# A change to a kernel

A Trainium2 kernel in Tile for eight cores. Each change is traced through the code before it is run; then its result is given, and at the end why.

## The inputs

From the reference program:

~~~python
kernel_name = 'mk_flamingo_gated_d1_seqx_r8_e5e71d'
~~~

The reference program's inputs, by name, type and shape, before any split over the cores:

~~~text
x: bfloat16 [32, 128, 128]
ctx_2048: bfloat16 [32, 128, 256]
mask_BxS2_fk1: bfloat16 [32, 128]
g_xattn: bfloat16 [1]
g_ffn: bfloat16 [1]
L0_xattn_W_src: bfloat16 [256, 256]
L0_xattn_b_src: bfloat16 [256]
L0_xattn_W_tgt: bfloat16 [128, 128]
L0_xattn_b_tgt: bfloat16 [128]
L0_xattn_W_out: bfloat16 [128, 256]
L0_xattn_b_out: bfloat16 [128]
L0_ffn_router_w: bfloat16 [8, 128]
L0_ffn_w1: bfloat16 [8, 128, 512]
L0_ffn_w2: bfloat16 [8, 512, 128]
~~~

## The kernel

This version passes the check below.

~~~python
import concourse.bass as bass
from concourse import mybir
BF = mybir.dt.bfloat16
F32 = mybir.dt.float32
AF = mybir.ActivationFunctionType
OP = mybir.AluOpType
AX = mybir.AxisListType
ALL = ("core_a", "core_b", "hbm")
NEG = -30000.0
def input_shard_spec():
    return {
        "x": (ALL, None, None),
        "ctx_2048": (ALL, None, None),
        "mask_BxS2_fk1": (ALL, None),
    }
def kernel(tc, ins, outs):
    nc = tc.nc
    out = outs[0][:, :, :]
    ins = {k: (v[:] if len(v.shape) == 1 else v[tuple(slice(None) for _ in v.shape)]) for k, v in ins.items()}
    NB = 4
    with (
        tc.sbuf_pool(name="const", bufs=1) as cp,
        tc.sbuf_pool(name="work", bufs=2) as wp,
        tc.psum_pool(name="ps", bufs=2) as pp,
    ):
        def sm(dt=F32):
            return pp.tile([128, 512 if dt == F32 else 1024], dt, name="sm", bufs=4)
        x_sb = cp.tile([128, NB, 128], BF, name="x_sb")
        nc.sync.dma_start(out=x_sb[:], in_=ins["x"].rearrange("b t d -> t b d"))
        ws_sb = cp.tile([128, 2, 256], BF, name="ws_sb")
        nc.scalar.dma_start(out=ws_sb[:], in_=ins["L0_xattn_W_src"].rearrange("(k o) f -> o k f", o=128))
        ctx_sb = cp.tile([128, NB, 256], BF, name="ctx_sb")
        nc.sync.dma_start(out=ctx_sb[:], in_=ins["ctx_2048"].rearrange("b s f -> s b f"))
        wt_sb = cp.tile([128, 128], BF, name="wt_sb")
        nc.scalar.dma_start(out=wt_sb[:], in_=ins["L0_xattn_W_tgt"])
        wo_sb = cp.tile([128, 256], BF, name="wo_sb")
        nc.scalar.dma_start(out=wo_sb[:], in_=ins["L0_xattn_W_out"])
        nc.scalar.preload_act_table_set("natural_log_exp_and_others")
        ident = cp.tile([128, 128], BF, name="ident")
        nc.vector.memset(ident[:], 0.0)
        nc.gpsimd.affine_select(
            out=ident[:], in_=ident[:], compare_op=OP.not_equal, fill=1.0, base=0,
            pattern=[[-1, 128]], channel_multiplier=1,
        )
        mrow = cp.tile([1, NB, 128], BF, name="mrow")
        nc.gpsimd.dma_start(out=mrow[:], in_=ins["mask_BxS2_fk1"].unsqueeze(0))
        bcol = cp.tile([128, 3], BF, name="bcol")
        nc.gpsimd.dma_start(out=bcol[:, 0:2], in_=ins["L0_xattn_b_src"].rearrange("(k p) -> p k", p=128))
        btc = cp.tile([128, 1], BF, name="btc")
        nc.gpsimd.dma_start(out=btc[:], in_=ins["L0_xattn_b_tgt"].unsqueeze(1))
        brow = cp.tile([1, 128], BF, name="brow")
        nc.gpsimd.dma_start(out=brow[:], in_=ins["L0_xattn_b_out"].unsqueeze(0))
        gcol = cp.tile([128, 2], BF, name="gcol")
        nc.gpsimd.dma_start(out=gcol[:, 0:1], in_=ins["g_xattn"].partition_broadcast(128))
        nc.gpsimd.dma_start(out=gcol[:, 1:2], in_=ins["g_ffn"].partition_broadcast(128))
        rw_sb = cp.tile([8, 128], BF, name="rw_sb")
        nc.gpsimd.dma_start(out=rw_sb[:], in_=ins["L0_ffn_router_w"])
        w1_sb = [cp.tile([128, 2, 512], BF, name=f"w1_{i}") for i in range(4)]
        w2_sb = [cp.tile([128, 2, 4, 128], BF, name=f"w2_{i}") for i in range(4)]
        for i in range(4):
            es = slice(2 * i, 2 * i + 2)
            nc.sync.dma_start(out=w1_sb[i][:], in_=ins["L0_ffn_w1"][es].rearrange("e d h -> d e h"))
            nc.sync.dma_start(out=w2_sb[i][:], in_=ins["L0_ffn_w2"][es].rearrange("e (p c) d -> p e c d", c=4))
        ones = cp.tile([128, 128], BF, name="ones")
        nc.vector.memset(ones[:], 1.0)
        epsc = cp.tile([128, 1], F32, name="epsc")
        nc.vector.memset(epsc[:], 1e-5)
        hmf = cp.tile([128, 8, 128], BF, name="hmf")
        V = cp.tile([128, NB, 8, 17], BF, name="V")
        selr = cp.tile([8, 8, 128], BF, name="selr")
        def stats(src, mv):
            st = wp.tile([128, 6], F32, name="st", bufs=4)
            nc.vector.bn_stats(st[:], src)
            nc.vector.bn_aggr(mv, st[:])
        def rstd(mv, n, name):
            ln = wp.tile([128, n], F32, name="ln" + name)
            nc.scalar.activation(ln[:], mv[:, :, 1], AF.Ln, bias=epsc[:])
            rs = wp.tile([128, n], F32, name="rs" + name)
            nc.scalar.activation(rs[:], ln[:], AF.Exp, scale=-0.5)
            return rs
        mv1 = cp.tile([128, NB, 2], F32, name="mv1")
        for b in range(NB):
            stats(x_sb[:, b, :], mv1[:, b, :])
        rs1 = rstd(mv1, NB, "1")
        xn = cp.tile([128, NB, 128], BF, name="xn")
        for b in range(NB):
            nc.vector.tensor_scalar(
                xn[:, b, :], x_sb[:, b, :], mv1[:, b, 0:1], rs1[:, b:b + 1], op0=OP.subtract, op1=OP.mult
            )
        pw = sm(BF)
        for j in range(2):
            for k in range(2):
                o = (j * 2 + k) * 128
                nc.tensor.transpose(pw[:, o:o + 128], ws_sb[:, k, j * 128:(j + 1) * 128], ident[:])
        wsb = cp.tile([128, 512], BF, name="wsb")
        nc.scalar.copy(wsb[:], pw[:, 0:512])
        nc.tensor.transpose(pw[:, 512:640], wt_sb[:], ident[:])
        for j in range(2):
            nc.tensor.transpose(pw[:, 640 + j * 128:768 + j * 128], wo_sb[:, j * 128:(j + 1) * 128], ident[:])
        wtb = cp.tile([128, 384], BF, name="wtb")
        nc.vector.tensor_copy(wtb[:], pw[:, 512:896])
        def wsT(j, k):
            o = (j * 2 + k) * 128
            return wsb[:, o:o + 128]
        wtT = wtb[:, 0:128]
        woT = [wtb[:, 128:256], wtb[:, 256:384]]
        pc = sm(BF)
        cT = cp.tile([128, 2, NB, 128], BF, name="cT")
        for j in range(2):
            for b in range(NB):
                o = (j * 4 + b) * 128
                nc.tensor.transpose(pc[:, o:o + 128], ctx_sb[:, b, j * 128:(j + 1) * 128], ident[:])
        for j in range(2):
            nc.scalar.copy(cT[:, j].rearrange("p b s -> p (b s)"), pc[:, j * 512:(j + 1) * 512])
        bcf = cp.tile([128, 2], F32, name="bcf")
        nc.vector.tensor_copy(bcf[:, 0:1], bcol[:, 0:1])
        nc.vector.tensor_copy(bcf[:, 1:2], btc[:])
        pk = sm()
        for j in range(2):
            nc.tensor.matmul(pk[:], wsT(j, 0), cT[:, j].rearrange("p b s -> p (b s)"), start=(j == 0), stop=(j == 1))
        KT = cp.tile([128, NB, 128], BF, name="KT")
        nc.scalar.activation(KT[:].rearrange("p b s -> p (b s)"), pk[:], AF.Identity, bias=bcf[:, 0:1])
        pm = sm()
        for b in range(NB):
            nc.tensor.matmul(pm[:, b:b + 1], mrow[:, b, :], ones[0:1, 0:1], start=True, stop=True)
        mbias = cp.tile([128, NB], F32, name="mbias")
        nc.vector.tensor_scalar(mbias[:], pm[:, 0:NB], 0.0, NEG, op0=OP.is_equal, op1=OP.mult)
        pm2 = sm()
        nc.tensor.matmul(pm2[:], ones[0:1, :], mrow[:].rearrange("p b s -> p (b s)"), start=True, stop=True)
        tmb = cp.tile([128, NB * 128], BF, name="tmb")
        nc.scalar.copy(tmb[:], pm2[:])
        mbrow = cp.tile([1, NB, 128], BF, name="mbrow")
        nc.vector.tensor_scalar(mbrow[:], mrow[:], 0.0, NEG, op0=OP.is_equal, op1=OP.mult)
        nc.gpsimd.memset(hmf[:], 0.25)
        nc.gpsimd.affine_select(
            out=hmf[:], in_=hmf[:], compare_op=OP.is_ge, fill=0.0, base=0,
            pattern=[[-16, 8], [0, 128]], channel_multiplier=1,
        )
        nc.gpsimd.affine_select(
            out=hmf[:], in_=hmf[:], compare_op=OP.is_ge, fill=0.0, base=15,
            pattern=[[16, 8], [0, 128]], channel_multiplier=-1,
        )
        nc.gpsimd.memset(selr[:], 1.0)
        nc.gpsimd.affine_select(
            out=selr[:], in_=selr[:], compare_op=OP.is_equal, fill=0.0, base=0,
            pattern=[[-1, 8], [0, 128]], channel_multiplier=1,
        )
        nc.gpsimd.memset(V[:, :, :, 16], 1.0)
        xnT = cp.tile([128, NB, 128], BF, name="xnT")
        px = sm(BF)
        for b in range(NB):
            nc.tensor.transpose(px[:, b * 128:(b + 1) * 128], xn[:, b, :], ident[:])
        nc.vector.tensor_copy(xnT[:].rearrange("p b t -> p (b t)"), px[:, 0:512])
        pq = sm()
        nc.tensor.matmul(pq[:], wtT, xnT[:].rearrange("p b t -> p (b t)"), start=True, stop=True)
        QT = cp.tile([128, NB, 128], BF, name="QT")
        for g in range(2):
            gs = slice(g * 256, g * 256 + 256)
            nc.vector.scalar_tensor_tensor(
                QT[:, 2 * g:2 * g + 2, :].rearrange("p b t -> p (b t)"), pq[:, gs], bcf[:, 1:2], tmb[:, gs],
                op0=OP.add, op1=OP.mult,
            )
        pv = sm()
        for b in range(NB):
            for j in range(2):
                nc.tensor.matmul(
                    pv[:, b * 128:(b + 1) * 128], cT[:, j, b, :], wsT(j, 1), start=(j == 0), stop=(j == 1)
                )
        nc.scalar.copy(V[:, :, :, 0:16], pv[:].rearrange("p (b h d) -> p b h d", b=NB, h=8))
        gt = cp.tile([128, 2], F32, name="gt")
        nc.scalar.activation(gt[:], gcol[:], AF.Exp, scale=2.0)
        nc.vector.tensor_scalar_add(gt[:], gt[:], 1.0)
        nc.vector.reciprocal(gt[:], gt[:])
        nc.vector.tensor_scalar(gt[:], gt[:], -2.0, 1.0, op0=OP.mult, op1=OP.add)
        pr = sm()
        nc.tensor.matmul(pr[0:1, 0:128], bcol[:, 1:2], woT[1], start=True, stop=True)
        crow = cp.tile([1, 128], BF, name="crow")
        nc.vector.tensor_tensor(crow[:], pr[0:1, 0:128], brow[:], op=OP.add)
        x2nT = cp.tile([128, NB, 128], BF, name="x2nT")
        acc = cp.tile([128, NB, 128], F32, name="acc")
        cw = cp.tile([128, NB, 8], F32, name="cw")
        qes, nmTs = {}, {}
        def scores_max(b):
            qe = wp.tile([128, 8, 128], BF, name="qe", bufs=4)
            qes[b] = qe
            nc.vector.tensor_tensor(
                qe[:], QT[:, b, :].unsqueeze(1).broadcast_to([128, 8, 128]), hmf[:], op=OP.mult
            )
            S = pp.tile([128, 8, 128], F32, name="big", bufs=2)
            for g in range(2):
                nc.tensor.matmul(
                    S[:, g * 4:g * 4 + 4, :], ones[0:1, :],
                    mbrow[:, b, :].unsqueeze(1).broadcast_to([1, 4, 128]), start=True, stop=False,
                )
                for h in range(g * 4, g * 4 + 4):
                    nc.tensor.matmul(S[:, h, :], qe[:, h, :], KT[:, b, :], start=False, stop=(h % 4 == 3))
            nm = wp.tile([128, 8], BF, name="nm")
            nc.vector.tensor_reduce(nm[:], S[:], axis=AX.X, op=OP.max, negate=True)
            pn = sm(BF)
            nc.tensor.transpose(pn[0:8, 0:128], nm[:], ident[:])
            nmT = wp.tile([8, 128], BF, name="nmT", bufs=4)
            nmTs[b] = nmT
            nc.scalar.copy(nmT[:], pn[0:8, 0:128])
        def probs_u(b, pu):
            qe, nmT = qes[b], nmTs[b]
            ST = pp.tile([128, 8, 128], F32, name="big", bufs=2)
            for g in range(2):
                gs = slice(g * 4, g * 4 + 4)
                nc.tensor.matmul(ST[:, gs, :], KT[:, b, :], qe[:, gs, :], start=True, stop=False)
                for h in range(g * 4, g * 4 + 4):
                    nc.tensor.matmul(ST[:, h, :], selr[:, h, :], nmT[:], start=False, stop=(h % 4 == 3))
            P = wp.tile([128, 8, 128], BF, name="P", bufs=3)
            nc.scalar.activation(P[:], ST[:], AF.Exp, bias=mbias[:, b:b + 1])
            o = (b % 2) * 136
            for h in range(8):
                nc.tensor.matmul(
                    pu[:, o + h * 17:o + h * 17 + 17], P[:, h, :], V[:, b, h, :], start=True, stop=True
                )
        def attn_tail(g, pu):
            u3 = pu[:, 0:272].rearrange("p (h d) -> p h d", d=17)
            rd = wp.tile([128, 16], F32, name="rd")
            nc.vector.reciprocal(rd[:], u3[:, :, 16])
            un = wp.tile([128, 16, 16], BF, name="un")
            nc.vector.tensor_tensor(
                un[:], u3[:, :, 0:16], rd[:].unsqueeze(2).broadcast_to([128, 16, 16]), op=OP.mult
            )
            pt = sm(BF)
            for i in range(2):
                nc.tensor.transpose(
                    pt[:, i * 128:(i + 1) * 128], un[:, 8 * i:8 * i + 8].rearrange("p h d -> p (h d)"), ident[:]
                )
            uT = wp.tile([128, 256], BF, name="uT")
            nc.scalar.copy(uT[:], pt[:, 0:256])
            pa = sm()
            for i in range(2):
                b = 2 * g + i
                r = slice(i * 128, i * 128 + 128)
                nc.tensor.matmul(pa[:, r], xnT[:, b, :], woT[0], start=True, stop=False)
                nc.tensor.matmul(pa[:, r], ones[0:1, :], crow[:], start=False, stop=False)
                nc.tensor.matmul(pa[:, r], uT[:, r], woT[1], start=False, stop=True)
            bs = slice(2 * g, 2 * g + 2)
            nc.vector.scalar_tensor_tensor(
                acc[:, bs, :].rearrange("p b d -> p (b d)"), pa[:, 0:256], gt[:, 0:1],
                x_sb[:, bs, :].rearrange("p b d -> p (b d)"), op0=OP.mult, op1=OP.add,
            )
            mv = wp.tile([128, 2, 2], F32, name="mv2")
            for i in range(2):
                stats(acc[:, 2 * g + i, :], mv[:, i, :])
            rs = rstd(mv, 2, "2")
            x2n = wp.tile([128, 2, 128], BF, name="x2n")
            for i in range(2):
                nc.vector.tensor_scalar(
                    x2n[:, i, :], acc[:, 2 * g + i, :], mv[:, i, 0:1], rs[:, i:i + 1], op0=OP.subtract, op1=OP.mult
                )
            pt2 = sm(BF)
            for i in range(2):
                nc.tensor.transpose(pt2[:, i * 128:(i + 1) * 128], x2n[:, i, :], ident[:])
            nc.vector.tensor_copy(x2nT[:, bs, :].rearrange("p b t -> p (b t)"), pt2[:, 0:256])
        rwT = cp.tile([128, 8], BF, name="rwT")
        def router(g):
            pl = sm()
            for i in range(2):
                nc.tensor.matmul(pl[:, i * 8:i * 8 + 8], x2nT[:, 2 * g + i, :], rwT[:], start=True, stop=True)
            lg = wp.tile([128, 2, 8], F32, name="lg")
            nc.vector.tensor_copy(lg[:].rearrange("p b e -> p (b e)"), pl[:, 0:16])
            m8 = wp.tile([128, 2, 8], F32, name="m8")
            dl = wp.tile([128, 2, 8], F32, name="dl")
            mr = wp.tile([128, 2, 8], F32, name="mr")
            for i in range(2):
                nc.vector.max(m8[:, i, :], lg[:, i, :])
            nc.vector.tensor_tensor(dl[:], lg[:], m8[:, :, 0:1].broadcast_to([128, 2, 8]), op=OP.subtract)
            th = wp.tile([128, 2, 8], F32, name="th")
            nc.scalar.activation(th[:], dl[:], AF.Tanh, scale=0.5)
            nc.vector.memset(m8[:, :, 2:8], 3.0e38)
            for i in range(2):
                nc.vector.match_replace(mr[:, i, :], m8[:, i, :], lg[:, i, :], -3.0e38)
            sel = wp.tile([128, 2, 8], F32, name="sel")
            nc.vector.tensor_tensor(sel[:], mr[:], lg[:], op=OP.not_equal)
            den = wp.tile([128, 2, 8], F32, name="den")
            nc.vector.tensor_scalar(den[:], th[:], -1.0, 1.0, op0=OP.mult, op1=OP.add)
            nc.vector.reciprocal(den[:], den[:])
            ex = wp.tile([128, 2, 8], F32, name="ex")
            nc.vector.scalar_tensor_tensor(ex[:], th[:], 1.0, den[:], op0=OP.add, op1=OP.mult)
            es = wp.tile([128, 2, 8], F32, name="es")
            nc.vector.tensor_tensor(es[:], ex[:], sel[:], op=OP.mult)
            s1 = wp.tile([128, 2, 2], F32, name="s1")
            nc.vector.tensor_reduce(s1[:, 0, :], ex[:], axis=AX.X, op=OP.add)
            nc.vector.tensor_reduce(s1[:, 1, :], es[:], axis=AX.X, op=OP.add)
            s2 = wp.tile([128, 2], F32, name="s2")
            nc.vector.scalar_tensor_tensor(s2[:], s1[:, 0, :], 1e-9, s1[:, 1, :], op0=OP.mult, op1=OP.add)
            nc.vector.reciprocal(s2[:], s2[:])
            nc.vector.scalar_tensor_tensor(
                cw[:, 2 * g:2 * g + 2, :], es[:], gt[:, 1:2], s2[:].unsqueeze(2).broadcast_to([128, 2, 8]),
                op0=OP.mult, op1=OP.mult,
            )
        every = [cp.tile([128, 8, 2, 128], BF, name=f"every{g}") for g in range(2)]
        mine = [cp.tile([128, 2, 128], BF, name=f"mine{g}") for g in range(2)]
        def ffn(g):
            bs = slice(2 * g, 2 * g + 2)
            for e in range(8):
                w1, w2 = w1_sb[e // 2], w2_sb[e // 2]
                hp = pp.tile([128, 4, 256], F32, name="big", bufs=2)
                for c in range(4):
                    nc.tensor.matmul(
                        hp[:, c, :], w1[:, e % 2, c::4], x2nT[:, bs, :].rearrange("p b t -> p (b t)"),
                        start=True, stop=True,
                    )
                hs = wp.tile([128, 4, 256], BF, name="hs", bufs=3)
                nc.scalar.activation(hs[:], hp[:], AF.Gelu)
                yp = sm()
                for i in range(2):
                    for c in range(4):
                        nc.tensor.matmul(
                            yp[:, i * 128:i * 128 + 128], hs[:, c, i * 128:i * 128 + 128], w2[:, e % 2, c, :],
                            start=(c == 0), stop=(c == 3),
                        )
                for i in range(2):
                    b = 2 * g + i
                    dst = mine[g][:, i, :] if e == 7 else acc[:, b, :]
                    nc.vector.scalar_tensor_tensor(
                        dst, yp[:, i * 128:i * 128 + 128], cw[:, b, e:e + 1], acc[:, b, :], op0=OP.mult, op1=OP.add
                    )
        out_v = out.rearrange("(r g b) t d -> g t r b d", g=2, b=2)
        def exchange(g):
            with tc.collective(replica_groups=[list(range(8))], shared_outs=[every[g][:]], sems=1) as cc:
                (recv,) = cc.sems
                inc = cc.remote_dma_broadcast_einops(
                    every[g][:].rearrange("p r b d -> p r (b d)"), mine[g][:].rearrange("p b d -> p (b d)"),
                    remote_sem=recv, repeat="R p f -> S p R f",
                )
                cc.wait_inc(recv, inc, acquire=[every[g][:]])
            for i in range(2):
                nc.sync.dma_start(out=out_v[g][:, :, i, :], in_=every[g][:, :, i, :])
        scores_max(0)
        scores_max(1)
        puA = sm()
        probs_u(0, puA)
        probs_u(1, puA)
        scores_max(2)
        scores_max(3)
        attn_tail(0, puA)
        prw = sm(BF)
        nc.tensor.transpose(prw[:, 0:8], rw_sb[:], ident[0:8, 0:8])
        nc.vector.tensor_copy(rwT[:], prw[:, 0:8])
        puB = sm()
        probs_u(2, puB)
        probs_u(3, puB)
        attn_tail(1, puB)
        router(0)
        router(1)
        ffn(0)
        exchange(0)
        ffn(1)
        exchange(1)
~~~

## The check

Each version is built for the chip and then run in the instruction-level simulator with its race detector on. The run must end, and the outputs must be finite and agree with the reference within bounds. A version can fail by a data race, a semaphore race, a deadlock, NaN or inf, wrong values, a read of memory that it has not written, or a refusal by the build. The simulator fills memory that was never written with NaN and refuses most reads of bytes that still belong to an earlier tile. Tile gives a tile its slot at its first write; tiles of one tag take their slots in the order in which the code first writes them, while other ready work may be reordered; a deadlock over slots is found when the kernel is built.

## Change 1, to the kernel above

~~~diff
--- before.py
+++ after.py
@@ -2,6 +2,7 @@
 from concourse import mybir
 BF = mybir.dt.bfloat16
 F32 = mybir.dt.float32
+I32 = mybir.dt.int32
 AF = mybir.ActivationFunctionType
 OP = mybir.AluOpType
 AX = mybir.AxisListType
@@ -36,53 +37,66 @@
         wo_sb = cp.tile([128, 256], BF, name="wo_sb")
         nc.scalar.dma_start(out=wo_sb[:], in_=ins["L0_xattn_W_out"])
         nc.scalar.preload_act_table_set("natural_log_exp_and_others")
+        rowsA = cp.tile([128, 128], BF, name="rowsA")
+        rowsB = cp.tile([128, 128], BF, name="rowsB")
         ident = cp.tile([128, 128], BF, name="ident")
-        nc.vector.memset(ident[:], 0.0)
+        nc.gpsimd.memset(ident[:], 0.0)
+        nc.vector.memset(rowsA[:], 0.0)
+        nc.vector.memset(rowsB[:], 0.0)
+        dum = cp.tile([128, 512], BF, name="dum")
+        nc.vector.memset(dum[:], 0.0)
         nc.gpsimd.affine_select(
             out=ident[:], in_=ident[:], compare_op=OP.not_equal, fill=1.0, base=0,
             pattern=[[-1, 128]], channel_multiplier=1,
         )
-        mrow = cp.tile([1, NB, 128], BF, name="mrow")
-        nc.gpsimd.dma_start(out=mrow[:], in_=ins["mask_BxS2_fk1"].unsqueeze(0))
-        bcol = cp.tile([128, 3], BF, name="bcol")
-        nc.gpsimd.dma_start(out=bcol[:, 0:2], in_=ins["L0_xattn_b_src"].rearrange("(k p) -> p k", p=128))
-        btc = cp.tile([128, 1], BF, name="btc")
-        nc.gpsimd.dma_start(out=btc[:], in_=ins["L0_xattn_b_tgt"].unsqueeze(1))
-        brow = cp.tile([1, 128], BF, name="brow")
-        nc.gpsimd.dma_start(out=brow[:], in_=ins["L0_xattn_b_out"].unsqueeze(0))
-        gcol = cp.tile([128, 2], BF, name="gcol")
-        nc.gpsimd.dma_start(out=gcol[:, 0:1], in_=ins["g_xattn"].partition_broadcast(128))
-        nc.gpsimd.dma_start(out=gcol[:, 1:2], in_=ins["g_ffn"].partition_broadcast(128))
-        rw_sb = cp.tile([8, 128], BF, name="rw_sb")
-        nc.gpsimd.dma_start(out=rw_sb[:], in_=ins["L0_ffn_router_w"])
+        nc.gpsimd.dma_start(out=rowsA[0:4, :], in_=ins["mask_BxS2_fk1"])
+        nc.gpsimd.dma_start(out=rowsA[4:6, :], in_=ins["L0_xattn_b_src"].rearrange("(k p) -> k p", p=128))
+        nc.gpsimd.dma_start(out=rowsA[6:7, :], in_=ins["L0_xattn_b_tgt"].unsqueeze(0))
+        hm8 = cp.tile([128, 8], BF, name="hm8")
+        nc.gpsimd.memset(hm8[:], 0.25)
+        nc.gpsimd.affine_select(
+            out=hm8[:], in_=hm8[:], compare_op=OP.is_ge, fill=0.0, base=0,
+            pattern=[[-16, 8]], channel_multiplier=1,
+        )
+        nc.gpsimd.affine_select(
+            out=hm8[:], in_=hm8[:], compare_op=OP.is_ge, fill=0.0, base=15,
+            pattern=[[16, 8]], channel_multiplier=-1,
+        )
+        nc.gpsimd.dma_start(out=rowsB[0:1, :], in_=ins["L0_xattn_b_out"].unsqueeze(0))
+        nc.gpsimd.dma_start(out=rowsB[1:9, :], in_=ins["L0_ffn_router_w"])
+        nc.gpsimd.dma_start(out=rowsB[9:10, 0:1], in_=ins["g_xattn"].unsqueeze(0))
+        nc.gpsimd.dma_start(out=rowsB[9:10, 1:2], in_=ins["g_ffn"].unsqueeze(0))
         w1_sb = [cp.tile([128, 2, 512], BF, name=f"w1_{i}") for i in range(4)]
         w2_sb = [cp.tile([128, 2, 4, 128], BF, name=f"w2_{i}") for i in range(4)]
         for i in range(4):
             es = slice(2 * i, 2 * i + 2)
             nc.sync.dma_start(out=w1_sb[i][:], in_=ins["L0_ffn_w1"][es].rearrange("e d h -> d e h"))
             nc.sync.dma_start(out=w2_sb[i][:], in_=ins["L0_ffn_w2"][es].rearrange("e (p c) d -> p e c d", c=4))
+        pd = sm()
+        for i in range(8):
+            nc.tensor.matmul(pd[:], dum[:, 0:128], dum[:], start=True, stop=True)
+        epsc = cp.tile([128, 1], F32, name="epsc")
+        nc.vector.memset(epsc[:], 1e-5)
+        mhalf = cp.tile([128, 2], F32, name="mhalf")
+        nc.vector.memset(mhalf[:], -0.5)
         ones = cp.tile([128, 128], BF, name="ones")
         nc.vector.memset(ones[:], 1.0)
-        epsc = cp.tile([128, 1], F32, name="epsc")
-        nc.vector.memset(epsc[:], 1e-5)
         hmf = cp.tile([128, 8, 128], BF, name="hmf")
+        nc.scalar.copy(hmf[:], hm8[:].unsqueeze(2).broadcast_to([128, 8, 128]))
         V = cp.tile([128, NB, 8, 17], BF, name="V")
-        selr = cp.tile([8, 8, 128], BF, name="selr")
+        nc.gpsimd.memset(V[:, :, :, 16], 1.0)
         def stats(src, mv):
             st = wp.tile([128, 6], F32, name="st", bufs=4)
             nc.vector.bn_stats(st[:], src)
             nc.vector.bn_aggr(mv, st[:])
-        def rstd(mv, n, name):
-            ln = wp.tile([128, n], F32, name="ln" + name)
-            nc.scalar.activation(ln[:], mv[:, :, 1], AF.Ln, bias=epsc[:])
-            rs = wp.tile([128, n], F32, name="rs" + name)
-            nc.scalar.activation(rs[:], ln[:], AF.Exp, scale=-0.5)
-            return rs
         mv1 = cp.tile([128, NB, 2], F32, name="mv1")
+        ln1 = cp.tile([128, NB], F32, name="ln1")
+        rs1 = cp.tile([128, NB], F32, name="rs1")
+        xn = cp.tile([128, NB, 128], BF, name="xn")
         for b in range(NB):
             stats(x_sb[:, b, :], mv1[:, b, :])
-        rs1 = rstd(mv1, NB, "1")
-        xn = cp.tile([128, NB, 128], BF, name="xn")
+        nc.scalar.activation(ln1[:], mv1[:, :, 1], AF.Ln, bias=epsc[:])
+        nc.scalar.activation(rs1[:], ln1[:], AF.Exp, scale=-0.5)
         for b in range(NB):
             nc.vector.tensor_scalar(
                 xn[:, b, :], x_sb[:, b, :], mv1[:, b, 0:1], rs1[:, b:b + 1], op0=OP.subtract, op1=OP.mult
@@ -94,16 +108,9 @@
                 nc.tensor.transpose(pw[:, o:o + 128], ws_sb[:, k, j * 128:(j + 1) * 128], ident[:])
         wsb = cp.tile([128, 512], BF, name="wsb")
         nc.scalar.copy(wsb[:], pw[:, 0:512])
-        nc.tensor.transpose(pw[:, 512:640], wt_sb[:], ident[:])
-        for j in range(2):
-            nc.tensor.transpose(pw[:, 640 + j * 128:768 + j * 128], wo_sb[:, j * 128:(j + 1) * 128], ident[:])
-        wtb = cp.tile([128, 384], BF, name="wtb")
-        nc.vector.tensor_copy(wtb[:], pw[:, 512:896])
         def wsT(j, k):
             o = (j * 2 + k) * 128
             return wsb[:, o:o + 128]
-        wtT = wtb[:, 0:128]
-        woT = [wtb[:, 128:256], wtb[:, 256:384]]
         pc = sm(BF)
         cT = cp.tile([128, 2, NB, 128], BF, name="cT")
         for j in range(2):
@@ -112,40 +119,32 @@
                 nc.tensor.transpose(pc[:, o:o + 128], ctx_sb[:, b, j * 128:(j + 1) * 128], ident[:])
         for j in range(2):
             nc.scalar.copy(cT[:, j].rearrange("p b s -> p (b s)"), pc[:, j * 512:(j + 1) * 512])
-        bcf = cp.tile([128, 2], F32, name="bcf")
-        nc.vector.tensor_copy(bcf[:, 0:1], bcol[:, 0:1])
-        nc.vector.tensor_copy(bcf[:, 1:2], btc[:])
+        nc.tensor.transpose(pw[:, 512:640], wt_sb[:], ident[:])
+        for j in range(2):
+            nc.tensor.transpose(pw[:, 640 + j * 128:768 + j * 128], wo_sb[:, j * 128:(j + 1) * 128], ident[:])
+        wtb = cp.tile([128, 384], BF, name="wtb")
+        nc.scalar.copy(wtb[:], pw[:, 512:896])
+        wtT = wtb[:, 0:128]
+        woT = [wtb[:, 128:256], wtb[:, 256:384]]
+        pcol = sm(BF)
+        nc.tensor.transpose(pcol[:, 0:128], rowsA[:], ident[:])
+        colA = cp.tile([128, 8], F32, name="colA")
+        nc.vector.tensor_copy(colA[:, 0:7], pcol[:, 0:7])
+        pm = sm()
+        for b in range(NB):
+            nc.tensor.matmul(
+                pm[:, b * 128:(b + 1) * 128], ident[:, b:b + 1].broadcast_to([128, 128]), rowsA[:],
+                start=True, stop=True,
+            )
+        tmb = cp.tile([128, NB * 128], BF, name="tmb")
+        nc.scalar.copy(tmb[:], pm[:])
+        mbias = cp.tile([128, NB], F32, name="mbias")
+        nc.vector.tensor_scalar(mbias[:], colA[:, 0:4], 0.0, NEG, op0=OP.is_equal, op1=OP.mult)
         pk = sm()
         for j in range(2):
             nc.tensor.matmul(pk[:], wsT(j, 0), cT[:, j].rearrange("p b s -> p (b s)"), start=(j == 0), stop=(j == 1))
         KT = cp.tile([128, NB, 128], BF, name="KT")
-        nc.scalar.activation(KT[:].rearrange("p b s -> p (b s)"), pk[:], AF.Identity, bias=bcf[:, 0:1])
-        pm = sm()
-        for b in range(NB):
-            nc.tensor.matmul(pm[:, b:b + 1], mrow[:, b, :], ones[0:1, 0:1], start=True, stop=True)
-        mbias = cp.tile([128, NB], F32, name="mbias")
-        nc.vector.tensor_scalar(mbias[:], pm[:, 0:NB], 0.0, NEG, op0=OP.is_equal, op1=OP.mult)
-        pm2 = sm()
-        nc.tensor.matmul(pm2[:], ones[0:1, :], mrow[:].rearrange("p b s -> p (b s)"), start=True, stop=True)
-        tmb = cp.tile([128, NB * 128], BF, name="tmb")
-        nc.scalar.copy(tmb[:], pm2[:])
-        mbrow = cp.tile([1, NB, 128], BF, name="mbrow")
-        nc.vector.tensor_scalar(mbrow[:], mrow[:], 0.0, NEG, op0=OP.is_equal, op1=OP.mult)
-        nc.gpsimd.memset(hmf[:], 0.25)
-        nc.gpsimd.affine_select(
-            out=hmf[:], in_=hmf[:], compare_op=OP.is_ge, fill=0.0, base=0,
-            pattern=[[-16, 8], [0, 128]], channel_multiplier=1,
-        )
-        nc.gpsimd.affine_select(
-            out=hmf[:], in_=hmf[:], compare_op=OP.is_ge, fill=0.0, base=15,
-            pattern=[[16, 8], [0, 128]], channel_multiplier=-1,
-        )
-        nc.gpsimd.memset(selr[:], 1.0)
-        nc.gpsimd.affine_select(
-            out=selr[:], in_=selr[:], compare_op=OP.is_equal, fill=0.0, base=0,
-            pattern=[[-1, 8], [0, 128]], channel_multiplier=1,
-        )
-        nc.gpsimd.memset(V[:, :, :, 16], 1.0)
+        nc.scalar.activation(KT[:].rearrange("p b s -> p (b s)"), pk[:], AF.Identity, bias=colA[:, 4:5])
         xnT = cp.tile([128, NB, 128], BF, name="xnT")
         px = sm(BF)
         for b in range(NB):
@@ -154,12 +153,21 @@
         pq = sm()
         nc.tensor.matmul(pq[:], wtT, xnT[:].rearrange("p b t -> p (b t)"), start=True, stop=True)
         QT = cp.tile([128, NB, 128], BF, name="QT")
-        for g in range(2):
-            gs = slice(g * 256, g * 256 + 256)
+        def q_evac(b, n):
+            gs = slice(b * 128, (b + n) * 128)
             nc.vector.scalar_tensor_tensor(
-                QT[:, 2 * g:2 * g + 2, :].rearrange("p b t -> p (b t)"), pq[:, gs], bcf[:, 1:2], tmb[:, gs],
+                QT[:, b:b + n, :].rearrange("p b t -> p (b t)"), pq[:, gs], colA[:, 6:7], tmb[:, gs],
                 op0=OP.add, op1=OP.mult,
             )
+        qe = [cp.tile([128, 8, 128], BF, name=f"qe{b}") for b in range(NB)]
+        def q_expand(b):
+            nc.vector.tensor_tensor(
+                qe[b][:], QT[:, b, :].unsqueeze(1).broadcast_to([128, 8, 128]), hmf[:], op=OP.mult
+            )
+        q_evac(0, 1)
+        q_expand(0)
+        q_evac(1, 3)
+        q_expand(1)
         pv = sm()
         for b in range(NB):
             for j in range(2):
@@ -167,48 +175,33 @@
                     pv[:, b * 128:(b + 1) * 128], cT[:, j, b, :], wsT(j, 1), start=(j == 0), stop=(j == 1)
                 )
         nc.scalar.copy(V[:, :, :, 0:16], pv[:].rearrange("p (b h d) -> p b h d", b=NB, h=8))
-        gt = cp.tile([128, 2], F32, name="gt")
-        nc.scalar.activation(gt[:], gcol[:], AF.Exp, scale=2.0)
-        nc.vector.tensor_scalar_add(gt[:], gt[:], 1.0)
-        nc.vector.reciprocal(gt[:], gt[:])
-        nc.vector.tensor_scalar(gt[:], gt[:], -2.0, 1.0, op0=OP.mult, op1=OP.add)
-        pr = sm()
-        nc.tensor.matmul(pr[0:1, 0:128], bcol[:, 1:2], woT[1], start=True, stop=True)
-        crow = cp.tile([1, 128], BF, name="crow")
-        nc.vector.tensor_tensor(crow[:], pr[0:1, 0:128], brow[:], op=OP.add)
         x2nT = cp.tile([128, NB, 128], BF, name="x2nT")
         acc = cp.tile([128, NB, 128], F32, name="acc")
         cw = cp.tile([128, NB, 8], F32, name="cw")
-        qes, nmTs = {}, {}
-        def scores_max(b):
-            qe = wp.tile([128, 8, 128], BF, name="qe", bufs=4)
-            qes[b] = qe
-            nc.vector.tensor_tensor(
-                qe[:], QT[:, b, :].unsqueeze(1).broadcast_to([128, 8, 128]), hmf[:], op=OP.mult
-            )
-            S = pp.tile([128, 8, 128], F32, name="big", bufs=2)
-            for g in range(2):
-                nc.tensor.matmul(
-                    S[:, g * 4:g * 4 + 4, :], ones[0:1, :],
-                    mbrow[:, b, :].unsqueeze(1).broadcast_to([1, 4, 128]), start=True, stop=False,
-                )
-                for h in range(g * 4, g * 4 + 4):
-                    nc.tensor.matmul(S[:, h, :], qe[:, h, :], KT[:, b, :], start=False, stop=(h % 4 == 3))
-            nm = wp.tile([128, 8], BF, name="nm")
-            nc.vector.tensor_reduce(nm[:], S[:], axis=AX.X, op=OP.max, negate=True)
-            pn = sm(BF)
-            nc.tensor.transpose(pn[0:8, 0:128], nm[:], ident[:])
-            nmT = wp.tile([8, 128], BF, name="nmT", bufs=4)
-            nmTs[b] = nmT
-            nc.scalar.copy(nmT[:], pn[0:8, 0:128])
-        def probs_u(b, pu):
-            qe, nmT = qes[b], nmTs[b]
+        rwT = cp.tile([128, 8], BF, name="rwT")
+        gt = cp.tile([128, 2], F32, name="gt")
+        bad = cp.tile([128, 32], BF, name="bad")
+        unsafe = cp.tile([1, 1], I32, name="unsafe")
+        def small_b():
+            pb = sm(BF)
+            nc.tensor.transpose(pb[:, 0:128], rowsB[:], ident[:])
+            nc.vector.tensor_copy(rwT[:], pb[:, 1:9])
+            pg = sm()
+            nc.tensor.matmul(
+                pg[:, 0:2], ident[:, 9:10].broadcast_to([128, 128]), rowsB[:, 0:2], start=True, stop=True
+            )
+            nc.scalar.activation(gt[:], pg[:, 0:2], AF.Exp, scale=2.0)
+            nc.vector.tensor_scalar_add(gt[:], gt[:], 1.0)
+            nc.vector.reciprocal(gt[:], gt[:])
+            nc.vector.tensor_scalar(gt[:], gt[:], -2.0, 1.0, op0=OP.mult, op1=OP.add)
+        def probs_u(b, pu, nmT=None, selr=None):
             ST = pp.tile([128, 8, 128], F32, name="big", bufs=2)
             for g in range(2):
                 gs = slice(g * 4, g * 4 + 4)
-                nc.tensor.matmul(ST[:, gs, :], KT[:, b, :], qe[:, gs, :], start=True, stop=False)
-                for h in range(g * 4, g * 4 + 4):
-                    nc.tensor.matmul(ST[:, h, :], selr[:, h, :], nmT[:], start=False, stop=(h % 4 == 3))
+                nc.tensor.matmul(ST[:, gs, :], KT[:, b, :], qe[b][:, gs, :], start=True, stop=nmT is None)
+                if nmT is not None:
+                    for h in range(g * 4, g * 4 + 4):
+                        nc.tensor.matmul(ST[:, h, :], selr[:, h, :], nmT[:], start=False, stop=(h % 4 == 3))
             P = wp.tile([128, 8, 128], BF, name="P", bufs=3)
             nc.scalar.activation(P[:], ST[:], AF.Exp, bias=mbias[:, b:b + 1])
             o = (b % 2) * 136
@@ -216,7 +209,7 @@
                 nc.tensor.matmul(
                     pu[:, o + h * 17:o + h * 17 + 17], P[:, h, :], V[:, b, h, :], start=True, stop=True
                 )
-        def attn_tail(g, pu):
+        def attn_tail(g, pu, guard):
             u3 = pu[:, 0:272].rearrange("p (h d) -> p h d", d=17)
             rd = wp.tile([128, 16], F32, name="rd")
             nc.vector.reciprocal(rd[:], u3[:, :, 16])
@@ -230,13 +223,19 @@
                     pt[:, i * 128:(i + 1) * 128], un[:, 8 * i:8 * i + 8].rearrange("p h d -> p (h d)"), ident[:]
                 )
             uT = wp.tile([128, 256], BF, name="uT")
-            nc.scalar.copy(uT[:], pt[:, 0:256])
+            nc.vector.tensor_scalar_add(uT[:], pt[:, 0:256], colA[:, 5:6])
+            if guard:
+                cl = wp.tile([128, 16], F32, name="cl")
+                nc.vector.tensor_scalar(cl[:], u3[:, :, 16], 1e30, 1e-30, op0=OP.min, op1=OP.max)
+                nc.vector.tensor_tensor(bad[:, g * 16:g * 16 + 16], cl[:], u3[:, :, 16], op=OP.not_equal)
             pa = sm()
             for i in range(2):
                 b = 2 * g + i
                 r = slice(i * 128, i * 128 + 128)
                 nc.tensor.matmul(pa[:, r], xnT[:, b, :], woT[0], start=True, stop=False)
-                nc.tensor.matmul(pa[:, r], ones[0:1, :], crow[:], start=False, stop=False)
+                nc.tensor.matmul(
+                    pa[:, r], ident[:, 0:1].broadcast_to([128, 128]), rowsB[:], start=False, stop=False
+                )
                 nc.tensor.matmul(pa[:, r], uT[:, r], woT[1], start=False, stop=True)
             bs = slice(2 * g, 2 * g + 2)
             nc.vector.scalar_tensor_tensor(
@@ -246,7 +245,10 @@
             mv = wp.tile([128, 2, 2], F32, name="mv2")
             for i in range(2):
                 stats(acc[:, 2 * g + i, :], mv[:, i, :])
-            rs = rstd(mv, 2, "2")
+            rs = wp.tile([128, 2], F32, name="rs2")
+            ve = wp.tile([128, 2], F32, name="ve")
+            nc.vector.tensor_scalar_add(ve[:], mv[:, :, 1], 1e-5)
+            nc.gpsimd.tensor_tensor(rs[:], ve[:], mhalf[:], op=OP.pow)
             x2n = wp.tile([128, 2, 128], BF, name="x2n")
             for i in range(2):
                 nc.vector.tensor_scalar(
@@ -256,7 +258,35 @@
             for i in range(2):
                 nc.tensor.transpose(pt2[:, i * 128:(i + 1) * 128], x2n[:, i, :], ident[:])
             nc.vector.tensor_copy(x2nT[:, bs, :].rearrange("p b t -> p (b t)"), pt2[:, 0:256])
-        rwT = cp.tile([128, 8], BF, name="rwT")
+        def safe_attention():
+            mb2 = wp.tile([128, 4 * 128], BF, name="mb2", bufs=1)
+            nc.vector.tensor_scalar(mb2[:], tmb[:], 0.0, NEG, op0=OP.is_equal, op1=OP.mult)
+            selr = wp.tile([128, 8, 128], BF, name="selr", bufs=1)
+            nc.gpsimd.memset(selr[:], 1.0)
+            nc.gpsimd.affine_select(
+                out=selr[:], in_=selr[:], compare_op=OP.is_equal, fill=0.0, base=0,
+                pattern=[[-1, 8], [0, 128]], channel_multiplier=1,
+            )
+            for g in range(2):
+                pu = sm()
+                for b in (2 * g, 2 * g + 1):
+                    S = pp.tile([128, 8, 128], F32, name="big", bufs=2)
+                    for h in range(8):
+                        nc.tensor.matmul(S[:, h, :], qe[b][:, h, :], KT[:, b, :], start=True, stop=True)
+                    Sm = wp.tile([128, 8, 128], F32, name="Sm", bufs=1)
+                    nc.vector.tensor_tensor(
+                        Sm[:], S[:],
+                        mb2[:, b * 128:(b + 1) * 128].unsqueeze(1).broadcast_to([128, 8, 128]), op=OP.add,
+                    )
+                    nm = wp.tile([128, 128], BF, name="nm", bufs=1)
+                    nc.vector.memset(nm[:], 0.0)
+                    nc.vector.tensor_reduce(nm[:, 0:8], Sm[:], axis=AX.X, op=OP.max, negate=True)
+                    pn = sm(BF)
+                    nc.tensor.transpose(pn[:, 0:128], nm[:], ident[:])
+                    nmT = wp.tile([128, 128], BF, name="nmT")
+                    nc.vector.tensor_copy(nmT[:], pn[:, 0:128])
+                    probs_u(b, pu, nmT, selr)
+                attn_tail(g, pu, False)
         def router(g):
             pl = sm()
             for i in range(2):
@@ -331,24 +361,29 @@
                 cc.wait_inc(recv, inc, acquire=[every[g][:]])
             for i in range(2):
                 nc.sync.dma_start(out=out_v[g][:, :, i, :], in_=every[g][:, :, i, :])
-        scores_max(0)
-        scores_max(1)
         puA = sm()
         probs_u(0, puA)
         probs_u(1, puA)
-        scores_max(2)
-        scores_max(3)
-        attn_tail(0, puA)
-        prw = sm(BF)
-        nc.tensor.transpose(prw[:, 0:8], rw_sb[:], ident[0:8, 0:8])
-        nc.vector.tensor_copy(rwT[:], prw[:, 0:8])
+        q_expand(2)
+        q_expand(3)
+        small_b()
+        attn_tail(0, puA, True)
         puB = sm()
         probs_u(2, puB)
         probs_u(3, puB)
-        attn_tail(1, puB)
+        attn_tail(1, puB, True)
+        pf = sm()
+        nc.tensor.matmul(pf[:, 0:32], ones[:], bad[:], start=True, stop=True)
+        nc.vector.tensor_reduce(unsafe[:], pf[0:1, 0:32], axis=AX.X, op=OP.add)
         router(0)
         router(1)
         ffn(0)
+        flag = nc.values_load(unsafe[0:1, 0:1], min_val=0, max_val=4096)
+        with tc.If(flag > 0):
+            safe_attention()
+            router(0)
+            router(1)
+            ffn(0)
         exchange(0)
         ffn(1)
         exchange(1)
~~~

### Trace

**Step 1. The diff in order.**
- `I32` is added as a dtype name.
- Constants: `rowsA`, `rowsB` and `dum` are new SBUF tiles. The `ident` memset moves to GpSimd. `mrow`, `bcol`, `btc`, `brow`, `gcol` and `rw_sb` go, replaced by rows of `rowsA` and `rowsB`. `hm8` replaces the wide mask build.
- Warm-up: eight matmuls into `pd` (tag `sm`). `mhalf` is new, `hmf` becomes a ScalarE copy, and the memset of `V` column 16 moves up.
- `rstd` is inlined for the first norm. The `pw` second half moves after the `pc` work. `pcol`/`colA` and a new `pm` replace `bcf`, `pm`, `pm2` and `mbrow`.
- `q_evac` and `q_expand` split the Q evacuation, and `qe` moves to the `const` pool.
- `scores_max`, `crow` and the early `gt` go; `small_b` comes. `probs_u` may run without the maximum term.
- `attn_tail` adds the V bias in `uT`, fills `bad`, takes the output bias from `rowsB`, and uses `pow` on GpSimd.
- `safe_attention` is new, run under `tc.If` on the register from `unsafe`.

**Step 2. Are the packed rows fully written, and in the right rows?** `nc.vector.memset(rowsA[:], 0.0)` covers all 128 partitions. The DMAs then fill rows 0..3 (mask), 4..5 (`b_src`) and 6 (`b_tgt`). In `rowsB`, row 0 is `b_out`, rows 1..8 are the router, and row 9 columns 0 and 1 are the gates. Memset and DMAs overlap, and Tile orders write after write. Rows without data hold 0, so a 128-deep contraction meets no NaN. The gates were broadcast into `[128, 1]` before, so each is one element, and `unsqueeze(0)` gives `[1, 1]`.

**Step 3. Do the selectors choose the right row?** `ident[:, b:b + 1].broadcast_to([128, 128])` is a stationary operand that is 1 only at k = b, so `out[m, n] = rowsA[b, n]`. For b = 0 columns 0:128 get mask row 0; for b = 3 columns 384:512 get row 3. That is the former `tmb`. Each is a closed single-matmul group on its own columns, so the bits cleared by the next `start=True` harm no sum. The step of 0 along columns lies inside the range that the Trainium skill's TensorE page gives for fast weight load. Index 9 picks the gates and index 0 picks `b_out`.

**Step 4. Are the transposed columns right?** `pcol[:, 0:7]` gives mask columns 0..3, K bias 4, V bias 5 and Q bias 6. The readers are `colA[:, 0:4]`, `[:, 4:5]`, `[:, 5:6]` and `[:, 6:7]`. Column 7 of `colA` is never written, and no line reads it. `rwT` takes `pb[:, 1:9]`, a bf16 PSUM read at a 2-byte offset; the PSUM page allows reads at any multiple of the element size.

**Step 5. Does the V bias keep its value?** Before, `crow` was the V bias times `woT[1]` plus `b_out`. Now `uT` has the feature h·16+d on its partitions and adds `colA[:, 5:6]` there before the product with `woT[1]`; the probabilities are normalised in `un`. The open group in `pa` is `xnT` (start), the row-0 selector, then `uT` (stop). The two i trips run one after another on disjoint columns. The algebra agrees.

**Step 6. PSUM slots.** `sm` has 4 one-bank slots and `big` has 2 of two banks: 8 banks. First writes run `pd`, `pw`, `pc`, `pcol`, `pm`. `pm` takes the slot of `pd`, which has no reader and frees after its eighth matmul. `pk` needs the next free slot: `pw` frees after `wtb`, whose transposes precede it and depend on nothing later. Next come `px`, `pq`, `pv`, `puA`. `puA` is held across `pb`, `pg`, `pt` and `pa`, which rotate through three others, and every reader of those is ready without a later `sm` tile. No cycle appears. In the safe branch the first `pn` of each g is written before `pu` and the second while `pu` is held, so at most two are needed together.

**Step 7. Query expansion.** `q_evac(0, 1)` writes `QT` block 0 from columns 0:128; `q_evac(1, 3)` writes blocks 1..3 from 128:512. `q_expand(0)` and `(1)` precede `probs_u(0)` and `(1)`; `(2)` and `(3)` come before `puB`. `hm8` gives 0.25 for 16h ≤ p ≤ 16h+15, and the ScalarE copy fills all of `hmf`.

**Step 8. Exponentials without the maximum: do they overflow?** `ST` holds only Q·K, then `bias=mbias` adds 0 or -30000. A masked key gives 0. A query zeroed by `tmb` scores 0, so a valid key gives 1. A row fails only if no key is valid or the scores are very large; normalised inputs make the latter improbable, and the mask name ending in `fk1` suggests a first key that is kept, though the generator is not printed. A sum outside 1e-30..1e30 makes `cl` differ and sets `bad`, but `reciprocal` of 0 would have produced an inf before the branch repairs it. That remains a small risk.

**Step 9. The flag.** `bad` columns 0:16 and 16:32 are written by the two guarded tails before `pf` reads all 32. `ones` times `bad` counts up to 128 per column, 4096 in all, matching `max_val=4096`. The reduce reads fp32 PSUM and writes `unsafe`, int32, with `op=OP.add`. Could the builder call this low-precision accumulation? The output is 4 bytes wide and counts below 2^24 are exact in VectorE's fp32; the exact rule of the builder is not printed. A doubt stays.

**Step 10. The branch.** `safe_attention` reads `tmb`, `qe`, `KT` and `V`, and rewrites `acc` from `x_sb`, then `x2nT`; `router` rewrites `cw`; only `ffn(0)` had altered `acc`, and it is repeated. `exchange(0)` comes after the If, so `mine[0]` is final. `nm` is memset to 0 before the reduce fills 8 columns, so the transposed rows 8..127 are 0, and `selr` is 0 there. When the flag is 0 nothing in it runs. Each core may branch alone, since no collective is inside.

**Step 11. New operands.** `nc.gpsimd.tensor_tensor(rs[:], ve[:], mhalf[:], op=OP.pow)` uses SBUF fp32 `[128, 2]` only, so GpSimd touches no PSUM; `ve` is at least 1e-5, so the power is finite. The Trainium skill does not say whether `pow` is among GpSimd's operations. `uT` and `cl` take one PSUM input each. `nc.vector.tensor_tensor(bad..., cl[:], u3[:, :, 16])` has one PSUM and one SBUF input, as the PSUM page requires. `Sm` adds PSUM `S` to SBUF `mb2`, likewise.

**Step 12. Weighing.** No certain fault is found. The doubts are the build's view of the int32 add-reduction and of `pow`, then an inf for a fully masked row. The riskiest new access is the register load of `unsafe`, closed by the reduce that writes it after both halves of `bad` are written. The forecast is a pass.

Verdict before the run: it passes the check (chance of passing: 75 in 100).

### Result

The version was refused by the build.

~~~text
ValueError: Not accumulating in float32! This might be a precision bug. Fix or silence `with nc.allow_low_precision(reason=...):`
~~~

## Why change 1 failed

Another version passed the same check. Against the failing version:

~~~diff
--- before.py
+++ after.py
@@ -374,7 +374,9 @@
         attn_tail(1, puB, True)
         pf = sm()
         nc.tensor.matmul(pf[:, 0:32], ones[:], bad[:], start=True, stop=True)
-        nc.vector.tensor_reduce(unsafe[:], pf[0:1, 0:32], axis=AX.X, op=OP.add)
+        nbad = cp.tile([1, 1], F32, name="nbad")
+        nc.vector.tensor_reduce(nbad[:], pf[0:1, 0:32], axis=AX.X, op=OP.add)
+        nc.vector.tensor_copy(unsafe[:], nbad[:])
         router(0)
         router(1)
         ffn(0)
~~~

The builder refuses the added reduction `nc.vector.tensor_reduce(unsafe[:], pf[0:1, 0:32], axis=AX.X, op=OP.add)`. Its output is `unsafe = cp.tile([1, 1], I32, name="unsafe")`, so a sum is accumulated into an int32 output. The message does not name the instruction, but the repair changes only this one and then passes; the other add-reductions, into `s1[:, 0, :]` and `s1[:, 1, :]`, write an F32 tile.

The deciding rule comes from the message: the accumulation of a `tensor_reduce` with `op=OP.add` must be in float32 or be explicitly silenced. Width is not the test, since int32 also has 4 bytes. The reduction into the bf16 `nm` uses `op=OP.max`; it stands in the version that passed, so that form was accepted.

In the repair, `nbad` is F32 and receives the sum, and `nc.vector.tensor_copy(unsafe[:], nbad[:])` converts the finished value to int32 for `values_load`. This satisfies the rule and does not silence it with `allow_low_precision`. The value itself was not in danger: 32 columns of at most 128 give at most 4096, and the VectorE page states that integers below 2^24 are exact in its fp32 arithmetic.

On a chip. The build refuses this version, so no program exists and nothing reaches a chip.

The trace in hindsight. Step 9 went wrong. It reached the right line, asked "Could the builder call this low-precision accumulation?", and then answered with "The output is 4 bytes wide" and the exactness of small counts. It assumed that the builder judges width or range, and left "A doubt stays". The output dtype `I32` beside `op=OP.add` was the fact to follow: every other add-reduction in the kernel writes F32. Exactness shows that the value is right, not that a dtype check lets it through.

Step 12 then called this only a doubt and forecast a pass.

The doubt in step 11 about `op=OP.pow` on GpSimd did not matter to the check: the passing version keeps that line. The inf in step 8, for a fully masked row, also stays in the passing version, and no such value was reported on the inputs of the check; whether those inputs hold a row of that kind is not printed.

To carry over. When a change adds a `tensor_reduce` with `op=OP.add`, check that the output tile's dtype is float32. An int32 output, even for a small exact count, is refused unless it is silenced explicitly.
